# A change to a kernel

A Trainium2 kernel in raw Bass. Each change is traced through the code before it is run; then its result is given, and at the end why.

## The kernel

This version passes the check below. Parts that the changes do not touch are left out, as marked.

~~~python
from contextlib import ExitStack
import numpy as np
import concourse.bass as bass
from concourse import mybir
F32 = mybir.dt.float32
BF16 = mybir.dt.bfloat16
ALU = mybir.AluOpType
ACT = mybir.ActivationFunctionType
AX_X = mybir.AxisListType.X
P = 128
NB = 16
T = 256
QT = T // P
C = 128
H = 16
D = C // H
NK = 1601
# ... lines 18 to 23 left out
NE = 8
FF = 256
FT = FF // P
QUADS = 4
HQ = H // QUADS
PARTS = 3
TERMS = PARTS * PARTS * D
ROWS = TERMS + PARTS
# ... lines 32 to 35 left out
EPS_LN, EPS_NORM, EPS_Q = 1e-5, 1e-8, 1e-5
CHUNK = 512
CHUNKS = [(c * CHUNK, min(CHUNK, NK - c * CHUNK)) for c in range(4)]
# ... lines 39 to 44 stand in the diff
        self.tiles = KT if cross else QT
        self.maxima = HQ * QT * (4 if cross else 1)
        self.tile0, self.mx0, self.cross_number = tile0, mx0, cross_number
def plan():
    jobs, tile, mx, xn = [[], []], 0, 0, 0
    for layer in range(2):
        for quad in range(QUADS):
            for cross in ((True, False) if layer == 0 else (True,)):
                j = Job(cross, layer, quad, sum(map(len, jobs)), tile, mx, xn)
                jobs[layer].append(j)
                tile, mx, xn = tile + j.tiles, mx + j.maxima, xn + cross
    return jobs, tile, mx, xn
JOBS, TILES, MAXIMA, CROSSES = plan()
NJ = sum(map(len, JOBS))
assert TILES % P_RING == 0 and TILES % ST_RING == 0 and MAXIMA % MX_RING == 0 and NJ % 2 == 0
def share(job, slots, slot):
    return range(job.maxima * slot // slots, job.maxima * (slot + 1) // slots)
def misc_order():
    out = []
    def context(layer):
        for what in ("ctxT", "key", "val"):
            out.extend(f"{what}{layer}.{c}" for c in range(4))
    def attention(layer):
        jobs = JOBS[layer]
        out.append(f"nT{jobs[0].number}")
        for n, job in enumerate(jobs):
            for slot in range(job.tiles):
                if slot == 1 and n:
                    out.append(f"Y{jobs[n - 1].number}")
                if slot == min(4, job.tiles - 1) and n + 1 < len(jobs):
                    out.append(f"nT{jobs[n + 1].number}")
        out.append(f"Y{jobs[-1].number}")
        out.extend([f"yT{layer}", f"proj{layer}"])
    context(0)
    out.extend(["xT0", "qc0", "q0", "k0", "v0"])
    attention(0)
    out.extend(["a1T", "hid.0", "hid.1", "a2T.0", "a2T.1", "ffn"])
    context(1)
    out.extend(["xT1", "qc1"])
    attention(1)
    out.extend(["xT2", "router", "prT"])
    for e in range(NE):
        out.extend([f"gate{e}", f"up{e}", f"down{e}"])
    out.append("downb")
    return {name: n for n, name in enumerate(out)}
MISC = misc_order()
NM = len(MISC)
# ... lines 92 to 107 left out
def flamingo_gated_blocks(nc, w, x_d, ctx_d, out_d):
# ... lines 109 to 112 left out
    with ExitStack() as stack:
# ... lines 114 to 139 left out
        wide_b = sb("wide_b", [P, 2, HID])
# ... lines 141 to 151 left out
        gate = sb("gate", [P, NE, FF])
        up = sb("up", [P, NE, FF])
        down = sb("down", [P, NE * FT, C])
# ... lines 155 to 162 left out
        kpart = [sb(f"kpart{i}", [P, NK], BF16) for i in range(PARTS)]
# ... lines 164 to 171 left out
        qpart = sb("qpart", [P, 3, PARTS, T], BF16)
# ... lines 173 to 182 left out
        probs = sb("probs", [P, P_RING, HQ * T])
# ... lines 184 to 187 left out
        npart = sb("npart", [P, 2, QT, PARTS, HQ], BF16)
        nT = sb("nT", [PARTS * HQ, 2, T], BF16)
# ... lines 190 to 214 left out
        ST = [stack.enter_context(nc.psum_tensor(f"ST{i}", [P, 2 * CHUNK], F32)) for i in range(ST_RING)]
        MX = [stack.enter_context(nc.psum_tensor(f"MX{i}", [P, CHUNK], F32)) for i in range(MX_RING)]
# ... lines 217 to 223 left out
        misc_full = sem("misc_full")
        misc_free = sem("misc_free")
        ctx_in, x_in, stored = sem("ctx_in"), sem("x_in"), sem("stored")
        kparts_ready = sem("kparts_ready")
        kx_in = [sem(f"kx_in{g}") for g in range(QUADS)]
        q_in = [sem(f"q_in{i}") for i in range(4)]
        qparts_ready = sem("qparts_ready")
        quad_scored = sem("quad_scored")
        self_scored = sem("self_scored")
        mean_ready, rstd_ready, xn_ready = sem("mean_ready"), sem("rstd_ready"), sem("xn_ready")
        mx_full, mx_free = sem("mx_full"), sem("mx_free")
        nm_ready, nparts_ready = sem("nm_ready"), sem("nparts_ready")
        max_in = [sem(f"max_in{i}") for i in range(2)]
        st_full, exp_done, masked, probs_free = sem("st_full"), sem("exp_done"), sem("masked"), sem("probs_free")
        yt_ready, y_ready = sem("yt_ready"), sem("y_ready")
        xb_ready = sem("xb_ready")
# ... lines 240 to 250 stand in the diff
        def use(b, name):
            return NM * b + MISC[name] + 1
        loads = [
# ... lines 254 to 270 left out
            (gate[:, :, :], w["L1_ffn_gate_w"].rearrange("e d f -> d e f")),
            (up[:, :, :], w["L1_ffn_up_w"].rearrange("e d f -> d e f")),
            (down[:, :, :], w["L1_ffn_down_w"].rearrange("e (t p) d -> p (e t) d", p=P)),
# ... lines 274 to 277 left out
        LOADED = 16 * len(loads)
        POOL_SET, DVE_SET, ACT_SET, PE_SET = 9, 6, 4, 2
# ... lines 280 to 305 stand in the diff
                        for r in range(PARTS):
# ... lines 307 to 324 stand in the diff
                    for i in range(PARTS):
# ... lines 326 to 347 stand in the diff
                send_queries(b, 0, QX[0], False)
                send_queries(b, 1, QS, False)
                send_queries(b, 2, KS, True)
                for job in JOBS[0]:
                    send_maximum(b, job)
                load_context(b, 1)
                send_keys(b, 1)
# ... lines 355 to 364 stand in the diff
            g = nc.gpsimd
            link(g.memset(ident[:, :], 0.0))
# ... lines 367 to 386 left out
            pool.wait_ge(pool_set, POOL_SET)
            pool.wait_ge(loaded, LOADED)
# ... lines 389 to 400 stand in the diff
                g.tensor_tensor(rms[:, site, :], rms[:, site, :], minus_half[:, 0:QT], ALU.pow).then_inc(rms_ready, 1)
# ... lines 402 to 428 stand in the diff
                link(g.tensor_copy(npart[:, k, :, 1, :], nres[:, k, :, :]))
                g.tensor_tensor(npart[:, k, :, 2, :], nres[:, k, :, :], npart[:, k, :, 1, :],
# ... lines 431 to 437 stand in the diff
                    v = v.rearrange("p (j q) -> p j q", j=HQ)[:, :, 0:P]
                else:
                    v = v[:, 0:HQ * P].rearrange("p (j q) -> p j q", j=HQ)
                g.affine_select(out=v, in_=v, pattern=[[0, HQ], [1, P]], compare_op=ALU.is_ge, fill=0.0, base=0,
                                channel_multiplier=-1).then_inc(masked, 1)
            def attention(b, layer):
                jobs = JOBS[layer]
                split_maximum(b, jobs[0])
                split_maximum(b, jobs[1])
                for n, job in enumerate(jobs):
                    if not job.cross:
                        for t in range(job.tiles):
                            mask_probs(b, job, t)
                    if n + 2 < len(jobs):
# ... lines 452 to 461 stand in the diff
                g.tensor_tensor(xb[:, layer, :, :], src[:, :, :], bb, ALU.add).then_inc(xb_ready, 1)
            with pool.Fori(0, NB) as b:
# ... lines 464 to 467 left out
                for which in range(3):
                    split_queries(b, which)
                attention(b, 0)
                rsqrt_norm(b, 1)
                rsqrt_rms(b, 0)
                pool.wait_ge(sq_ready, b + 1)
                stand_alone(pool)
                g.tensor_scalar(h2[:, :, :], h2[:, :, :], act_s[:, 0:1], act_b[:, 0:1], ALU.mult,
                                ALU.add).then_inc(h2_ready, 1)
                rsqrt_rms(b, 1)
                split_keys(b, 1)
# ... lines 479 to 485 left out
        def _(act):
            a = nc.scalar
            link = Link(act, act_step, ACT_STEPS)
            act.sem_inc(exp_done, ST_RING)
# ... lines 490 to 503 left out
            link(a.mul(down[:, :, :], down[:, :, :], tf_half[:, 0:1]))
            a.mul(down_b[:, :], down_b[:, :], tf[0:NE, 1:2]).then_inc(act_set, 1)
# ... lines 506 to 522 stand in the diff
                    filled(b, f"val{layer}.{c}")
                    t0, rows = 4 * c, (P if c < 3 else TAIL)
                    t1 = min(t0 + 4, KT)
                    a.copy(VX[layer][0:rows, t0:t1, :, 0:D],
                           MS[0:rows, 0:(t1 - t0) * C].rearrange("p (t h d) -> p t h d", h=H, d=D)).then_inc(misc_free, 1)
            def turned(b, name, dst, src):
                filled(b, name)
# ... lines 530 to 549 stand in the diff
                turn_maximum(b, jobs[0])
                for n, job in enumerate(jobs):
                    for t in range(job.tiles):
# ... lines 553 to 560 stand in the diff
                            take_values(b, jobs[n - 1])
                        if t == min(4, job.tiles - 1) and n + 1 < len(jobs):
                            turn_maximum(b, jobs[n + 1])
                take_values(b, jobs[-1])
            with act.Fori(0, NB) as b:
# ... lines 566 to 568 left out
                queries(b, 0, "qc0", 0)
                queries(b, 1, "q0", 1)
# ... lines 571 to 584 stand in the diff
                for t in range(QT):
                    turned(b, f"a2T.{t}", a2T[:, t, :, :], MSB[:, 0:HID].rearrange("p (k q) -> p k q", k=HT))
                context(b, 1)
                turned(b, "xT1", xnT[:, 1, :], MS[:, 0:T])
                queries(b, 3, "qc1", 3)
# ... lines 590 to 596 stand in the diff
                    filled(b, f"gate{e}")
                    for t in range(FT):
# ... lines 599 to 601 left out
                    last.then_inc(misc_free, 1)
                link.end_turn()
        @block.vector
        def _(dve):
            v = nc.vector
            link = Link(dve, dve_step, DVE_STEPS)
            dve.sem_inc(mx_free, MX_RING)
# ... lines 609 to 627 left out
            def layer_norm(b, site, src):
                for t in range(QT):
                    s = v.bn_stats(stats[:, site, t, :], src[:, t, :])
                link(s)
                stand_alone(dve)
# ... lines 633 to 646 stand in the diff
                else:
                    t = n % QT
                    keys = (t + 1) * P
                    stand_alone(dve)
                    ins = v.tensor_tensor_reduce(out=mxs[:, 0:keys], in0=bank[:, 0:keys], in1=causal[:, 2 * P - keys:2 * P],
                                                 scale=1.0, scalar=LOWEST, op0=ALU.add, op1=ALU.max,
# ... lines 653 to 663 stand in the diff
                                    negate=True).then_inc(nm_ready, 1)
                else:
# ... lines 666 to 672 stand in the diff
                v.tensor_tensor(dst[:, :, job.quad * HQ:(job.quad + 1) * HQ, :], y[:, :, :, 0:D],
                                rden[:, :, :].unsqueeze(3).broadcast_to([P, QT, HQ, D]), ALU.mult).then_inc(misc_free, 1)
            def attention(b, layer):
                jobs = JOBS[layer]
                for job in jobs[0:2]:
                    for n in range(job.maxima):
                        maximum(b, job, n)
                    negate_maximum(b, job)
                for n, job in enumerate(jobs):
                    for t in range(job.tiles):
                        if n + 2 < len(jobs):
                            for m in share(jobs[n + 2], job.tiles, t):
                                maximum(b, jobs[n + 2], m)
                        if t == 1 and n:
                            divide(b, jobs[n - 1])
                    if n + 2 < len(jobs):
# ... lines 689 to 699 stand in the diff
                link(v.reciprocal(qs[:, site, :], amax[:, site, :]))
                link(v.tensor_scalar(qs[:, site, :], qs[:, site, :], 127.0, None, ALU.mult))
                back = wstat[:, 0:1] if site == 0 else ma2t[:, 0:1]
                v.tensor_scalar(dq[:, site, :], amax[:, site, :], 1.0 / 127.0, back, ALU.mult, ALU.mult)
                for t in range(QT):
                    s = v.tensor_scalar(xh[:, t, :], xh[:, t, :], qs[:, site, t:t + 1], MAGIC, ALU.mult, ALU.add)
# ... lines 706 to 719 stand in the diff
                src = pr
                for n in range(2):
# ... lines 722 to 731 left out
                link(v.tensor_tensor(pr[:, :, :], pr[:, :, :], hot[:, 0, :, :], ALU.mult))
                link(v.tensor_reduce(r1[:, 1, :], pr[:, :, :], AX_X, ALU.add))
# ... lines 734 to 799 stand in the diff
        @block.tensor
        def _(pe):
            t_ = nc.tensor
            pe.sem_inc(probs_free, P_RING)
            pe.sem_inc(quad_scored, QUADS)
# ... lines 805 to 815 left out
            t_.transpose(ST[1][:, CHUNK:CHUNK + 2 * NE * FT], bias_rows[:, :],
                         ident[0:2 * NE * FT, 0:2 * NE * FT]).then_inc(pe_set, 1)
# ... lines 818 to 826 stand in the diff
                    for t in range(4 * c, min(4 * c + 4, KT)):
                        n = P if t < FULL else TAIL
                        last = t_.transpose(MS[0:CC, (t % 4) * P:(t % 4) * P + n], ctx[0:n, t * CC:(t + 1) * CC], ident[0:n, 0:n])
                    last.then_inc(misc_full, 1)
                for c, (at, n) in enumerate(CHUNKS):
                    open_misc(b, f"key{layer}.{c}")
                    t_.matmul(MS[:, 0:n], wck[layer][:, :], ctxT[:, at:at + n], start=True, stop=True).then_inc(misc_full, 1)
                for c in range(len(CHUNKS)):
# ... lines 835 to 839 left out
                    last.then_inc(misc_full, 1)
            def turn_tokens(b, name, src):
                for t in range(QT):
                    last = t_.transpose(MS[:, t * P:(t + 1) * P], src[:, t, :], ident[:, :])
                last.then_inc(misc_full, 1)
            def by_channel(b, name, weight, site):
                open_misc(b, name)
                t_.matmul(MS[:, 0:T], weight[:, :], xnT[:, site, :], start=True, stop=True).then_inc(misc_full, 1)
            def maximum(b, job, n):
# ... lines 849 to 860 stand in the diff
                    rhs = KX[0:TERMS, h, at:at + keys]
                else:
                    j, t = n // QT, n % QT
                    h, keys, q = job.quad * HQ + j, (t + 1) * P, QS
                    rhs = KS[0:TERMS, h, 0:keys]
# ... lines 866 to 872 stand in the diff
                                        npart[:, job.number % 2, t, :, :].rearrange("p r h -> p (r h)"), ident_b[:, :])
                last.then_inc(misc_full, 1)
# ... lines 875 to 882 stand in the diff
                        n, lo, q, keys = (P if t < FULL else TAIL), 0, QX[job.layer], KX
                    else:
                        n, lo, q, keys = P, t * P, QS, KS
                    last = t_.matmul(ST[k % ST_RING][0:n, j * (T - lo):(j + 1) * (T - lo)], keys[:, h, t * P:t * P + n],
                                     q[:, h, lo:T], start=True, stop=True)
                last.then_inc(st_full, 1)
# ... lines 889 to 899 stand in the diff
                for j in range(HQ):
                    h = job.quad * HQ + j
                    last = t_.matmul(PV[32 * j:32 * j + D + 1, lo:T], vals[0:n, t, h, :],
                                     probs[0:n, k % P_RING, j * (T - lo):(j + 1) * (T - lo)],
                                     start=(t == 0), stop=(t == job.tiles - 1))
                    if t == job.tiles - 1 and j == 0:
                        last.then_inc(quad_scored if job.cross else self_scored, 1)
# ... lines 907 to 913 stand in the diff
            def attention(b, layer):
                jobs = JOBS[layer]
                for job in jobs[0:2]:
                    for n in range(job.maxima):
                        maximum(b, job, n)
                turn_maximum(b, jobs[0])
                before = None
                for n, job in enumerate(jobs):
                    for t in range(job.tiles):
                        score(b, job, t)
                        if before is not None:
                            values(b, *before)
                        before = (job, t)
                        if n + 2 < len(jobs):
                            for m in share(jobs[n + 2], job.tiles, t):
# ... lines 929 to 931 left out
                        if t == min(4, job.tiles - 1) and n + 1 < len(jobs):
                            turn_maximum(b, jobs[n + 1])
                values(b, *before)
# ... lines 935 to 941 stand in the diff
                    last = t_.matmul(MS[:, t * C:(t + 1) * C], yT[:, t * P:(t + 1) * P], (wo1 if layer else wp0)[:, :],
                                     start=True, stop=True)
                last.then_inc(misc_full, 1)
# ... lines 945 to 951 stand in the diff
                by_channel(b, "k0", wk0, 0)
                open_misc(b, "v0")
                for t in range(QT):
                    last = t_.matmul(MS[:, t * C:(t + 1) * C], xnT[:, 0, t * P:(t + 1) * P], wv0[:, :], start=True, stop=True)
# ... lines 956 to 962 stand in the diff
                for t in range(QT):
                    open_misc(b, f"hid.{t}")
# ... lines 965 to 971 stand in the diff
                open_misc(b, "ffn")
                for t in range(QT):
                    for k in range(HT):
                        last = t_.matmul(MS[:, t * C:(t + 1) * C], a2T[:, t, k, :], t2T[:, k, :], start=(k == 0),
                                         stop=(k == HT - 1))
# ... lines 977 to 988 stand in the diff
                    last = t_.matmul(MS[:, t * NE:(t + 1) * NE], xnT[:, 2, t * P:(t + 1) * P], rwT[:, :], start=True, stop=True)
                last.then_inc(misc_full, 1)
# ... lines 991 to 993 left out
                last.then_inc(misc_full, 1)
                for e in range(NE):
                    for name, weight in (("gate", gate), ("up", up)):
# ... lines 997 to 1000 left out
                        last.then_inc(misc_full, 1)
                    open_misc(b, f"down{e}")
                    for t in range(QT):
                        for f in range(FT):
                            last = t_.matmul(MS[:, t * C:(t + 1) * C], hh[:, f, t * P:(t + 1) * P],
                                             down[:, e * FT + f, :], start=(f == 0), stop=(f == FT - 1))
                    last.then_inc(misc_full, 1)
                open_misc(b, "downb")
                for t in range(QT):
                    last = t_.matmul(MS[:, t * C:(t + 1) * C], prT[:, t * P:(t + 1) * P], down_b[:, :], start=True, stop=True)
                last.then_inc(misc_full, 1)
# ... lines 1012 to 1034 left out
~~~

## The check

Each version is built for the chip and then run in the instruction-level simulator with its race detector on. The run must end, and the outputs must be finite and agree with the reference within bounds. A version can fail by a data race, a semaphore race, a deadlock, NaN or inf, wrong values, a read of memory that it has not written, or a refusal by the build. The simulator fills memory that was never written with NaN and refuses most reads of bytes that still belong to an earlier tile.

## Change 1, to the kernel above

~~~diff
--- before.py
+++ after.py
@@ -39,6 +39,7 @@
 MXW = [401, 401, 401, 398]
 MX0 = [0, 401, 802, 1203]
 P_RING, ST_RING, MX_RING = 2, 2, 2
+BASE = 1
 class Job:
     def __init__(self, cross, layer, quad, number, tile0, mx0, cross_number):
         self.cross, self.layer, self.quad, self.number = cross, layer, quad, number
@@ -240,11 +241,16 @@
         ssq_ready, rms_ready = sem("ssq_ready"), sem("rms_ready")
         a1_ready, a2_ready, sq_ready, h2_ready = sem("a1_ready"), sem("a2_ready"), sem("sq_ready"), sem("h2_ready")
         lg_ready, e_ready, wts_ready = sem("lg_ready"), sem("e_ready"), sem("wts_ready")
+        counted = [misc_full, misc_free, ctx_in, x_in, stored, kparts_ready, *kx_in, *q_in, qparts_ready, quad_scored,
+                   self_scored, mean_ready, rstd_ready, xn_ready, mx_full, mx_free, nm_ready, nparts_ready, *max_in,
+                   st_full, exp_done, masked, probs_free, yt_ready, y_ready, xb_ready, ssq_ready, rms_ready, a1_ready,
+                   a2_ready, sq_ready, h2_ready, lg_ready, e_ready, wts_ready]
         key_rows = nc.dram_tensor("key_rows", [2, PARTS, P, NK], BF16, kind="Internal").ap()
         query_rows = nc.dram_tensor("query_rows", [4, PARTS, P, T], BF16, kind="Internal").ap()
         max_rows = nc.dram_tensor("max_rows", [2, PARTS * HQ, T], BF16, kind="Internal").ap()
         key_out, max_out = sem("key_out"), [sem(f"max_out{i}") for i in range(2)]
         q_out = [sem(f"q_out{i}") for i in range(4)]
+        counted += [key_out, *max_out, *q_out]
         block = stack.enter_context(nc.Block())
         def stand_alone(eng):
             eng.sem_inc(passed, 1)
@@ -280,26 +286,28 @@
         SENT = 16 * PARTS * PARTS
         @block.sync
         def _(sp):
+            for s in counted:
+                sp.sem_inc(s, BASE)
             for dst, src in loads:
                 sp.dma_start(dst, src).then_inc(loaded, 16)
             sp.wait_ge(pool_set, POOL_SET)
             def load_context(b, layer):
-                sp.wait_ge(misc_full, use(b, "ctxT0.3") if layer else NM * b)
+                sp.wait_ge(misc_full, (use(b, "ctxT0.3") if layer else NM * b) + BASE)
                 stand_alone(sp)
                 sp.dma_start(ctx[:, 0:FULL * CC], ctx_main[b]).then_inc(ctx_in, 16)
                 sp.dma_start(ctx[0:TAIL, FULL * CC:KT * CC], ctx_tail[b]).then_inc(ctx_in, 16)
             def send_keys(b, layer):
-                sp.wait_ge(kparts_ready, len(CHUNKS) * (2 * b + layer + 1))
+                sp.wait_ge(kparts_ready, len(CHUNKS) * (2 * b + layer + 1) + BASE)
                 stand_alone(sp)
                 for g in range(QUADS):
-                    sp.wait_ge(kx_in[g], SENT * (2 * b + layer))
+                    sp.wait_ge(kx_in[g], SENT * (2 * b + layer) + BASE)
                     stand_alone(sp)
                 for i in range(PARTS):
                     sp.dma_start(key_rows[layer, i], kpart[i][:, :]).then_inc(key_out, 16)
-                sp.wait_ge(key_out, 16 * PARTS * (2 * b + layer + 1))
+                sp.wait_ge(key_out, 16 * PARTS * (2 * b + layer + 1) + BASE)
                 stand_alone(sp)
                 for g in range(QUADS):
-                    sp.wait_ge(quad_scored, CROSSES * b + layer * QUADS + g + 1)
+                    sp.wait_ge(quad_scored, CROSSES * b + layer * QUADS + g + 1 + BASE)
                     stand_alone(sp)
                     for i in range(PARTS):
                         src = key_rows[layer, i, g * HQ * D:(g + 1) * HQ * D, :].rearrange("(h d) n -> d h n", d=D)
@@ -307,18 +315,18 @@
                             row = (i * PARTS + r) * D
                             sp.dma_start(KX[row:row + D, g * HQ:(g + 1) * HQ, :], src).then_inc(kx_in[g], 16)
             def send_queries(b, which, dst, key_side):
-                sp.wait_ge(qparts_ready, 4 * b + which + 1)
-                stand_alone(sp)
-                sp.wait_ge(q_in[which], SENT * b)
+                sp.wait_ge(qparts_ready, 4 * b + which + 1 + BASE)
+                stand_alone(sp)
+                sp.wait_ge(q_in[which], SENT * b + BASE)
                 stand_alone(sp)
                 sp.dma_start(query_rows[which].rearrange("r p n -> p r n"), qpart[:, which % 3, :, :]).then_inc(q_out[which], 16)
-                sp.wait_ge(q_out[which], 16 * b + 16)
+                sp.wait_ge(q_out[which], 16 * b + 16 + BASE)
                 stand_alone(sp)
                 if which in (1, 2):
-                    sp.wait_ge(self_scored, QUADS * b)
+                    sp.wait_ge(self_scored, QUADS * b + BASE)
                     stand_alone(sp)
                 else:
-                    sp.wait_ge(quad_scored, CROSSES * b + (QUADS if which == 3 else 0))
+                    sp.wait_ge(quad_scored, (CROSSES * b + (QUADS if which == 3 else 0)) + BASE)
                     stand_alone(sp)
                 for j in range(PARTS):
                     src = query_rows[which, j].rearrange("(h d) n -> d h n", d=D)
@@ -326,22 +334,22 @@
                         row = ((j * PARTS + i) if key_side else (i * PARTS + j)) * D
                         sp.dma_start(dst[row:row + D, :, :], src).then_inc(q_in[which], 16)
             def send_maximum(b, job):
-                sp.wait_ge(misc_free, use(b, f"nT{job.number}"))
+                sp.wait_ge(misc_free, use(b, f"nT{job.number}") + BASE)
                 stand_alone(sp)
                 k, before = job.number % 2, NJ // 2 * b + job.number // 2
                 q = QX[job.layer] if job.cross else QS
-                sp.wait_ge(max_in[k], 16 * before)
+                sp.wait_ge(max_in[k], 16 * before + BASE)
                 stand_alone(sp)
                 sp.dma_start(max_rows[k], nT[:, k, :]).then_inc(max_out[k], 16)
-                sp.wait_ge(max_out[k], 16 * before + 16)
+                sp.wait_ge(max_out[k], 16 * before + 16 + BASE)
                 stand_alone(sp)
                 sp.dma_start(q[TERMS:ROWS, job.quad * HQ:(job.quad + 1) * HQ, :],
                              max_rows[k].rearrange("(r h) n -> r h n", h=HQ)).then_inc(max_in[k], 16)
             with sp.Fori(0, NB) as b:
                 load_context(b, 0)
-                sp.wait_ge(xb_ready, 2 * b)
-                stand_alone(sp)
-                sp.wait_ge(xn_ready, 4 * b)
+                sp.wait_ge(xb_ready, 2 * b + BASE)
+                stand_alone(sp)
+                sp.wait_ge(xn_ready, 4 * b + BASE)
                 stand_alone(sp)
                 sp.dma_start(x0[:, :, :], x_v[b]).then_inc(x_in, 16)
                 send_keys(b, 0)
@@ -355,10 +363,10 @@
                 send_queries(b, 3, QX[1], False)
                 for job in JOBS[1]:
                     send_maximum(b, job)
-                sp.wait_ge(misc_free, use(b, "downb"))
+                sp.wait_ge(misc_free, use(b, "downb") + BASE)
                 stand_alone(sp)
                 sp.dma_start(out_v[b], acc[:, :, :]).then_inc(stored, 16)
-            sp.wait_ge(stored, 16 * NB)
+            sp.wait_ge(stored, 16 * NB + BASE)
         @block.gpsimd
         def _(pool):
             link = Link(pool, pool_step, POOL_STEPS, lambda: stand_alone(pool))
@@ -389,12 +397,12 @@
             pool.wait_ge(act_set, ACT_SET)
             pool.wait_ge(dve_set, DVE_SET)
             def rsqrt_norm(b, site):
-                pool.wait_ge(mean_ready, 4 * b + site + 1)
+                pool.wait_ge(mean_ready, 4 * b + site + 1 + BASE)
                 stand_alone(pool)
                 link(g.tensor_scalar(rstd[:, site, :], mv[:, site, :, 1], EPS_LN, 1.0, ALU.add, ALU.mult))
                 g.tensor_tensor(rstd[:, site, :], rstd[:, site, :], minus_half[:, 0:QT], ALU.pow).then_inc(rstd_ready, 1)
             def rsqrt_rms(b, site):
-                pool.wait_ge(ssq_ready, 2 * b + site + 1)
+                pool.wait_ge(ssq_ready, 2 * b + site + 1 + BASE)
                 stand_alone(pool)
                 link(g.tensor_scalar(rms[:, site, :], ssq[:, site, :], 1.0 / (HID if site else C), EPS_NORM,
                                      ALU.mult, ALU.add))
@@ -402,27 +410,27 @@
             def split_keys(b, layer):
                 for c, (at, n) in enumerate(CHUNKS):
                     s = slice(at, at + n)
-                    pool.wait_ge(misc_free, use(b, f"key{layer}.{c}"))
+                    pool.wait_ge(misc_free, use(b, f"key{layer}.{c}") + BASE)
                     stand_alone(pool)
                     link(g.tensor_tensor(kres[:, 0:n], kf[:, 0:n], kpart[0][:, s], ALU.subtract))
                     link(g.tensor_copy(kpart[1][:, s], kres[:, 0:n]))
                     g.tensor_tensor(kpart[2][:, s], kres[:, 0:n], kpart[1][:, s], ALU.subtract).then_inc(kparts_ready, 1)
-                    pool.wait_ge(kparts_ready, len(CHUNKS) * (2 * b + layer) + c + 1)
+                    pool.wait_ge(kparts_ready, len(CHUNKS) * (2 * b + layer) + c + 1 + BASE)
                     stand_alone(pool)
             def split_queries(b, which):
-                pool.wait_ge(misc_free, use(b, ("qc0", "q0", "k0", "qc1")[which]))
+                pool.wait_ge(misc_free, use(b, ("qc0", "q0", "k0", "qc1")[which]) + BASE)
                 stand_alone(pool)
                 w = which % 3
                 link(g.tensor_tensor(qres[:, :], qf[:, which % 2, :], qpart[:, w, 0, :], ALU.subtract))
                 link(g.tensor_copy(qpart[:, w, 1, :], qres[:, :]))
                 g.tensor_tensor(qpart[:, w, 2, :], qres[:, :], qpart[:, w, 1, :], ALU.subtract).then_inc(qparts_ready, 1)
-                pool.wait_ge(qparts_ready, 4 * b + which + 1)
+                pool.wait_ge(qparts_ready, 4 * b + which + 1 + BASE)
                 stand_alone(pool)
             def split_maximum(b, job):
                 k = job.number % 2
-                pool.wait_ge(nm_ready, NJ * b + job.number + 1)
+                pool.wait_ge(nm_ready, NJ * b + job.number + 1 + BASE)
                 stand_alone(pool)
-                pool.wait_ge(misc_full, use(b, f"nT{job.number - 2}") if job.number >= 2 else NM * b)
+                pool.wait_ge(misc_full, (use(b, f"nT{job.number - 2}") if job.number >= 2 else NM * b) + BASE)
                 stand_alone(pool)
                 link(g.tensor_copy(npart[:, k, :, 0, :], nm[:, k, :, :]))
                 link(g.tensor_tensor(nres[:, k, :, :], nm[:, k, :, :], npart[:, k, :, 0, :], ALU.subtract))
@@ -431,7 +439,7 @@
                                 ALU.subtract).then_inc(nparts_ready, 1)
             def mask_probs(b, job, t):
                 k = job.tile0 + t
-                pool.wait_ge(exp_done, TILES * b + k + 1 + ST_RING)
+                pool.wait_ge(exp_done, TILES * b + k + 1 + ST_RING + BASE)
                 stand_alone(pool)
                 v = probs[:, k % P_RING, :]
                 if t == 0:
@@ -452,10 +460,10 @@
                         split_maximum(b, jobs[n + 2])
             def residual_bias(b, layer):
                 if layer == 0:
-                    pool.wait_ge(x_in, 16 * b + 16)
+                    pool.wait_ge(x_in, 16 * b + 16 + BASE)
                     stand_alone(pool)
                 else:
-                    pool.wait_ge(misc_free, use(b, "ffn"))
+                    pool.wait_ge(misc_free, use(b, "ffn") + BASE)
                     stand_alone(pool)
                 src = x2 if layer else x0
                 bb = bp[layer][:, :].unsqueeze(1).broadcast_to([P, QT, C])
@@ -506,17 +514,17 @@
             a.mul(ma2t[:, :], wstat[:, 1:2], tf[:, 0:1]).then_inc(act_set, 1)
             act.wait_ge(act_set, ACT_SET)
             def filled(b, name):
-                act.wait_ge(misc_full, use(b, name))
+                act.wait_ge(misc_full, use(b, name) + BASE)
             def context(b, layer):
                 for c, (at, n) in enumerate(CHUNKS):
                     filled(b, f"ctxT{layer}.{c}")
                     a.copy(ctxT[0:CC, at:at + n], MS[0:CC, 0:n]).then_inc(misc_free, 1)
                 for c, (at, n) in enumerate(CHUNKS):
                     filled(b, f"key{layer}.{c}")
-                    act.wait_ge(kparts_ready, len(CHUNKS) * (2 * b + layer) + c)
+                    act.wait_ge(kparts_ready, len(CHUNKS) * (2 * b + layer) + c + BASE)
                     if c == 0:
                         for g in range(QUADS):
-                            act.wait_ge(kx_in[g], SENT * (2 * b + layer))
+                            act.wait_ge(kx_in[g], SENT * (2 * b + layer) + BASE)
                     a.copy(kf[:, 0:n], MS[:, 0:n])
                     a.copy(kpart[0][:, at:at + n], MS[:, 0:n]).then_inc(misc_free, 1)
                 for c in range(len(CHUNKS)):
@@ -530,20 +538,20 @@
                 a.copy(dst, src).then_inc(misc_free, 1)
             def queries(b, which, name, bias):
                 filled(b, name)
-                act.wait_ge(qparts_ready, 4 * b + max(which - 1, 0))
-                act.wait_ge(q_in[which], SENT * b)
+                act.wait_ge(qparts_ready, 4 * b + max(which - 1, 0) + BASE)
+                act.wait_ge(q_in[which], SENT * b + BASE)
                 if which in (0, 3):
-                    act.wait_ge(q_in[3 - which], SENT * (b + (which == 3)))
+                    act.wait_ge(q_in[3 - which], SENT * (b + (which == 3)) + BASE)
                 v = bias_col[:, bias:bias + 1]
                 a.activation(qf[:, which % 2, :], MS[:, 0:T], ACT.Identity, bias=v)
                 a.activation(qpart[:, which % 3, 0, :], MS[:, 0:T], ACT.Identity, bias=v).then_inc(misc_free, 1)
             def turn_maximum(b, job):
                 filled(b, f"nT{job.number}")
-                act.wait_ge(max_in[job.number % 2], 16 * (NJ // 2 * b + job.number // 2))
+                act.wait_ge(max_in[job.number % 2], 16 * (NJ // 2 * b + job.number // 2) + BASE)
                 a.copy(nT[:, job.number % 2, :], MSB[0:PARTS * HQ, 0:T]).then_inc(misc_free, 1)
             def take_values(b, job):
-                act.wait_ge(probs_free, TILES * b + job.tile0 + job.tiles + P_RING)
-                act.wait_ge(misc_full, use(b, f"Y{job.number - 2}") if job.number >= 2 else NM * b)
+                act.wait_ge(probs_free, TILES * b + job.tile0 + job.tiles + P_RING + BASE)
+                act.wait_ge(misc_full, (use(b, f"Y{job.number - 2}") if job.number >= 2 else NM * b) + BASE)
                 a.copy(yt[:, job.number % 2, :], PV[:, 0:T]).then_inc(yt_ready, 1)
             def attention(b, layer):
                 jobs = JOBS[layer]
@@ -553,8 +561,8 @@
                         k = job.tile0 + t
                         rows = TAIL if job.cross and t == FULL else P
                         cols = HQ * T if job.cross or t == 0 else HQ * P
-                        act.wait_ge(st_full, TILES * b + k + 1)
-                        act.wait_ge(probs_free, TILES * b + k + 1)
+                        act.wait_ge(st_full, TILES * b + k + 1 + BASE)
+                        act.wait_ge(probs_free, TILES * b + k + 1 + BASE)
                         a.activation(probs[0:rows, k % P_RING, 0:cols], ST[k % ST_RING][0:rows, 0:cols],
                                      ACT.Exp).then_inc(exp_done, 1)
                         if t == 0 and n:
@@ -571,14 +579,14 @@
                 queries(b, 2, "k0", 2)
                 attention(b, 0)
                 turned(b, "yT0", yT[:, :], MS[:, 0:T])
-                act.wait_ge(xn_ready, 4 * b + 2)
+                act.wait_ge(xn_ready, 4 * b + 2 + BASE)
                 for t in range(QT):
                     sq = a.activation(h2[:, t, 0:C], xn[:, 1, t, :], ACT.Square, accum_out=ssq[:, 0, t:t + 1])
                 sq.then_inc(ssq_ready, 1)
                 turned(b, "a1T", a1T[:, :], MSB[:, 0:T])
-                act.wait_ge(misc_free, use(b, "hid.1"))
+                act.wait_ge(misc_free, use(b, "hid.1") + BASE)
                 a.activation(h2[:, :, :], hr[:, :, :], ACT.Square).then_inc(sq_ready, 1)
-                act.wait_ge(h2_ready, b + 1)
+                act.wait_ge(h2_ready, b + 1 + BASE)
                 for t in range(QT):
                     sq = a.activation(hr[:, t, :], h2[:, t, :], ACT.Square, accum_out=ssq[:, 1, t:t + 1])
                 sq.then_inc(ssq_ready, 1)
@@ -590,7 +598,7 @@
                 attention(b, 1)
                 turned(b, "yT1", yT[:, :], MS[:, 0:T])
                 turned(b, "xT2", xnT[:, 2, :], MS[:, 0:T])
-                act.wait_ge(lg_ready, b + 1)
+                act.wait_ge(lg_ready, b + 1 + BASE)
                 a.activation(lg[:, :, :], lg[:, :, :], ACT.Exp).then_inc(e_ready, 1)
                 turned(b, "prT", prT, MS[0:NE, 0:T])
                 for e in range(NE):
@@ -633,14 +641,14 @@
                 for t in range(QT):
                     s = v.bn_aggr(mv[:, site, t, :], stats[:, site, t, :])
                 s.then_inc(mean_ready, 1)
-                dve.wait_ge(rstd_ready, 4 * b + site + 1)
+                dve.wait_ge(rstd_ready, 4 * b + site + 1 + BASE)
                 for t in range(QT):
                     s = v.tensor_scalar(xn[:, site % 2, t, :], src[:, t, :], mv[:, site, t, 0:1], rstd[:, site, t:t + 1],
                                         ALU.subtract, ALU.mult)
                 s.then_inc(xn_ready, 1)
             def maximum(b, job, n):
                 k = job.mx0 + n
-                dve.wait_ge(mx_full, MAXIMA * b + k + 1)
+                dve.wait_ge(mx_full, MAXIMA * b + k + 1 + BASE)
                 bank = MX[k % MX_RING]
                 if job.cross:
                     ins = v.reduce_max(mx[:, job.number % 2, n:n + 1], bank[:, 0:MXW[n % 4]], AX_X)
@@ -653,11 +661,11 @@
                                                  accum_out=mx[:, job.number % 2, n:n + 1])
                 ins.then_inc(mx_free, 1)
                 if not job.cross:
-                    dve.wait_ge(mx_free, MAXIMA * b + k + 1 + MX_RING)
+                    dve.wait_ge(mx_free, MAXIMA * b + k + 1 + MX_RING + BASE)
             def negate_maximum(b, job):
                 k = job.number % 2
-                dve.wait_ge(mx_free, MAXIMA * b + job.mx0 + job.maxima + MX_RING)
-                dve.wait_ge(nparts_ready, NJ * b + max(job.number - 1, 0))
+                dve.wait_ge(mx_free, MAXIMA * b + job.mx0 + job.maxima + MX_RING + BASE)
+                dve.wait_ge(nparts_ready, NJ * b + max(job.number - 1, 0) + BASE)
                 out = nm[:, k, :, :].rearrange("p t h -> p h t")
                 if job.cross:
                     v.tensor_reduce(out, mx[:, k, :].rearrange("p (h t c) -> p h t c", h=HQ, t=QT), AX_X, ALU.max,
@@ -666,7 +674,7 @@
                     v.tensor_scalar(out, mx[:, k, 0:HQ * QT].rearrange("p (h t) -> p h t", t=QT), -1.0, None,
                                     ALU.mult).then_inc(nm_ready, 1)
             def divide(b, job):
-                dve.wait_ge(misc_full, use(b, f"Y{job.number}"))
+                dve.wait_ge(misc_full, use(b, f"Y{job.number}") + BASE)
                 y = MS[:, 0:QT * P].rearrange("p (t j r) -> p t j r", t=QT, j=HQ)
                 link(v.reciprocal(rden[:, :, :], y[:, :, :, D]))
                 dst = yx[job.layer] if job.cross else ys
@@ -689,11 +697,11 @@
                         negate_maximum(b, jobs[n + 2])
                 divide(b, jobs[-1])
             def project(b, layer, dst):
-                dve.wait_ge(misc_full, use(b, f"proj{layer}"))
-                dve.wait_ge(xb_ready, 2 * b + layer + 1)
+                dve.wait_ge(misc_full, use(b, f"proj{layer}") + BASE)
+                dve.wait_ge(xb_ready, 2 * b + layer + 1 + BASE)
                 v.tensor_tensor(dst[:, :, :], MS[:, 0:T].rearrange("p (t c) -> p t c", t=QT), xb[:, layer, :, :],
                                 ALU.add).then_inc(misc_free, 1)
-                dve.wait_ge(misc_free, use(b, f"proj{layer}"))
+                dve.wait_ge(misc_free, use(b, f"proj{layer}") + BASE)
             def quantise(b, site, xh, q, ready):
                 link(v.tensor_reduce(amax[:, site, :], xh, AX_X, ALU.max, apply_absolute_value=True))
                 link(v.tensor_scalar(amax[:, site, :], amax[:, site, :], EPS_Q, None, ALU.max))
@@ -706,14 +714,14 @@
                 link(s)
                 v.tensor_scalar(q, xh, MAGIC, None, ALU.subtract).then_inc(ready, 1)
             def route(b):
-                dve.wait_ge(misc_full, use(b, "router"))
+                dve.wait_ge(misc_full, use(b, "router") + BASE)
                 L = MS[:, 0:QT * NE].rearrange("p (t e) -> p t e", t=QT)
                 def wide(ap):
                     return ap.unsqueeze(2).broadcast_to([P, QT, NE])
                 index = index_score[:, :].unsqueeze(1).broadcast_to([P, QT, NE])
                 link(v.tensor_reduce(r1[:, 0, :], L, AX_X, ALU.max))
                 v.tensor_tensor(lg[:, :, :], L, wide(r1[:, 0, :]), ALU.subtract).then_inc(lg_ready, 1)
-                dve.wait_ge(e_ready, b + 1)
+                dve.wait_ge(e_ready, b + 1 + BASE)
                 link(v.tensor_reduce(r1[:, 1, :], lg[:, :, :], AX_X, ALU.add))
                 link(v.reciprocal(r1[:, 2, :], r1[:, 1, :]))
                 link(v.tensor_tensor(pr[:, :, :], lg[:, :, :], wide(r1[:, 2, :]), ALU.mult))
@@ -734,66 +742,66 @@
                 link(v.tensor_scalar(r1[:, 1, :], r1[:, 1, :], 1e-9, None, ALU.add))
                 link(v.reciprocal(r1[:, 2, :], r1[:, 1, :]))
                 v.tensor_tensor(wts[:, :, :], pr[:, :, :], wide(r1[:, 2, :]), ALU.mult).then_inc(misc_free, 1)
-                dve.wait_ge(misc_free, use(b, "router"))
+                dve.wait_ge(misc_free, use(b, "router") + BASE)
             with dve.Fori(0, NB) as b:
                 link.start_turn(b)
-                dve.wait_ge(x_in, 16 * b + 16)
+                dve.wait_ge(x_in, 16 * b + 16 + BASE)
                 layer_norm(b, 0, x0)
-                dve.wait_ge(misc_full, use(b, "v0"))
+                dve.wait_ge(misc_full, use(b, "v0") + BASE)
                 for t in range(QT):
                     s = v.tensor_tensor(VS[:, t, :, 0:D], MS[:, t * C:(t + 1) * C].rearrange("p (h d) -> p h d", d=D),
                                         bv0[:, :].rearrange("p (h d) -> p h d", d=D), ALU.add)
                 s.then_inc(misc_free, 1)
                 attention(b, 0)
-                dve.wait_ge(misc_free, use(b, f"Y{JOBS[0][-1].number}"))
+                dve.wait_ge(misc_free, use(b, f"Y{JOBS[0][-1].number}") + BASE)
                 v.tensor_tensor(yx[0][:, :, :, :], yx[0][:, :, :, :], ys[:, :, :, :], ALU.add).then_inc(y_ready, 1)
                 project(b, 0, x1)
                 layer_norm(b, 1, x1)
-                dve.wait_ge(rms_ready, 2 * b + 1)
+                dve.wait_ge(rms_ready, 2 * b + 1 + BASE)
                 for t in range(QT):
                     s = v.scalar_tensor_tensor(out=xh1[:, t, :], in0=xn[:, 1, t, :], scalar=rms[:, 0, t:t + 1],
                                                in1=nw1[:, :], op0=ALU.mult, op1=ALU.mult)
                 link(s)
                 quantise(b, 0, xh1[:, :, :], a1[:, :, :], a1_ready)
                 for t in range(QT):
-                    dve.wait_ge(misc_full, use(b, f"hid.{t}"))
+                    dve.wait_ge(misc_full, use(b, f"hid.{t}") + BASE)
                     v.tensor_scalar(hr[:, t, :], MS[:, :], 0.0, dq[:, 0, t:t + 1], ALU.max, ALU.mult).then_inc(misc_free, 1)
-                dve.wait_ge(rms_ready, 2 * b + 2)
+                dve.wait_ge(rms_ready, 2 * b + 2 + BASE)
                 for t in range(QT):
                     s = v.scalar_tensor_tensor(out=hr[:, t, :], in0=h2[:, t, :], scalar=rms[:, 1, t:t + 1],
                                                in1=nw2[:, :], op0=ALU.mult, op1=ALU.mult)
                 link(s)
                 quantise(b, 1, hr[:, :, :], a2[:, :, :], a2_ready)
-                dve.wait_ge(misc_full, use(b, "ffn"))
+                dve.wait_ge(misc_full, use(b, "ffn") + BASE)
                 for t in range(QT):
                     s = v.scalar_tensor_tensor(out=x2[:, t, :], in0=MS[:, t * C:(t + 1) * C], scalar=dq[:, 1, t:t + 1],
                                                in1=x1[:, t, :], op0=ALU.mult, op1=ALU.add)
                 s.then_inc(misc_free, 1)
-                dve.wait_ge(misc_free, use(b, "ffn"))
+                dve.wait_ge(misc_free, use(b, "ffn") + BASE)
                 layer_norm(b, 2, x2)
                 attention(b, 1)
                 project(b, 1, x3)
                 layer_norm(b, 3, x3)
                 route(b)
                 for e in range(NE):
-                    dve.wait_ge(misc_free, use(b, f"gate{e}"))
+                    dve.wait_ge(misc_free, use(b, f"gate{e}") + BASE)
                     link(v.scalar_tensor_tensor(out=tg, in0=tg, scalar=1.0, in1=gb,
                                                 op0=ALU.add, op1=ALU.mult))
-                    dve.wait_ge(misc_full, use(b, f"up{e}"))
+                    dve.wait_ge(misc_full, use(b, f"up{e}") + BASE)
                     for t in range(FT):
                         n = NE * FT + e * FT + t
                         s = v.scalar_tensor_tensor(out=hh[:, t, :], in0=MS[:, t * T:(t + 1) * T],
                                                    scalar=bias_gu[:, n:n + 1], in1=tg[:, t, :], op0=ALU.add, op1=ALU.mult)
                     s.then_inc(misc_free, 1)
-                    dve.wait_ge(misc_full, use(b, f"down{e}"))
+                    dve.wait_ge(misc_full, use(b, f"down{e}") + BASE)
                     src = acc if e else x3
                     for t in range(QT):
                         s = v.scalar_tensor_tensor(out=acc[:, t, :], in0=MS[:, t * C:(t + 1) * C],
                                                    scalar=wts[:, t, e:e + 1], in1=src[:, t, :], op0=ALU.mult, op1=ALU.add)
                     s.then_inc(misc_free, 1)
-                    dve.wait_ge(misc_free, use(b, f"down{e}"))
-                dve.wait_ge(misc_full, use(b, "downb"))
-                dve.wait_ge(stored, 16 * b)
+                    dve.wait_ge(misc_free, use(b, f"down{e}") + BASE)
+                dve.wait_ge(misc_full, use(b, "downb") + BASE)
+                dve.wait_ge(stored, 16 * b + BASE)
                 v.tensor_tensor(acc[:, :, :], MS[:, 0:T].rearrange("p (t c) -> p t c", t=QT), acc[:, :, :],
                                 ALU.add).then_inc(misc_free, 1)
                 link.end_turn()
@@ -818,9 +826,9 @@
             pe.wait_ge(dve_set, DVE_SET)
             pe.wait_ge(act_set, ACT_SET)
             def open_misc(b, name):
-                pe.wait_ge(misc_free, NM * b + MISC[name])
+                pe.wait_ge(misc_free, NM * b + MISC[name] + BASE)
             def context(b, layer):
-                pe.wait_ge(ctx_in, 32 * (2 * b + layer + 1))
+                pe.wait_ge(ctx_in, 32 * (2 * b + layer + 1) + BASE)
                 for c in range(len(CHUNKS)):
                     open_misc(b, f"ctxT{layer}.{c}")
                     stand_alone(pe)
@@ -849,12 +857,12 @@
                 k = job.mx0 + n
                 if n == 0:
                     if job.cross:
-                        pe.wait_ge(kx_in[job.quad], SENT * (2 * b + job.layer + 1))
-                        pe.wait_ge(q_in[3 if job.layer else 0], SENT * b + SENT)
+                        pe.wait_ge(kx_in[job.quad], SENT * (2 * b + job.layer + 1) + BASE)
+                        pe.wait_ge(q_in[3 if job.layer else 0], SENT * b + SENT + BASE)
                     elif job.quad == 0:
-                        pe.wait_ge(q_in[1], SENT * b + SENT)
-                        pe.wait_ge(q_in[2], SENT * b + SENT)
-                pe.wait_ge(mx_free, MAXIMA * b + k + 1)
+                        pe.wait_ge(q_in[1], SENT * b + SENT + BASE)
+                        pe.wait_ge(q_in[2], SENT * b + SENT + BASE)
+                pe.wait_ge(mx_free, MAXIMA * b + k + 1 + BASE)
                 if job.cross:
                     j, t, c = n // (QT * 4), n // 4 % QT, n % 4
                     h, keys, at, q = job.quad * HQ + j, MXW[c], MX0[c], QX[job.layer]
@@ -866,7 +874,7 @@
                 t_.matmul(MX[k % MX_RING][:, 0:keys], q[0:TERMS, h, t * P:(t + 1) * P], rhs, start=True,
                           stop=True).then_inc(mx_full, 1)
             def turn_maximum(b, job):
-                pe.wait_ge(nparts_ready, NJ * b + job.number + 1)
+                pe.wait_ge(nparts_ready, NJ * b + job.number + 1 + BASE)
                 open_misc(b, f"nT{job.number}")
                 for t in range(QT):
                     last = t_.transpose(MSB[0:PARTS * HQ, t * P:(t + 1) * P],
@@ -875,8 +883,8 @@
             def score(b, job, t):
                 k = job.tile0 + t
                 if t == 0:
-                    pe.wait_ge(max_in[job.number % 2], 16 * (NJ // 2 * b + job.number // 2 + 1))
-                pe.wait_ge(exp_done, TILES * b + k + 1)
+                    pe.wait_ge(max_in[job.number % 2], 16 * (NJ // 2 * b + job.number // 2 + 1) + BASE)
+                pe.wait_ge(exp_done, TILES * b + k + 1 + BASE)
                 for j in range(HQ):
                     h = job.quad * HQ + j
                     if job.cross:
@@ -889,11 +897,11 @@
             def values(b, job, t):
                 k = job.tile0 + t
                 if t == 0:
-                    pe.wait_ge(yt_ready, NJ * b + job.number)
+                    pe.wait_ge(yt_ready, NJ * b + job.number + BASE)
                 if job.cross:
-                    pe.wait_ge(exp_done, TILES * b + k + 1 + ST_RING)
+                    pe.wait_ge(exp_done, TILES * b + k + 1 + ST_RING + BASE)
                 else:
-                    pe.wait_ge(masked, QUADS * QT * b + job.quad * QT + t + 1)
+                    pe.wait_ge(masked, QUADS * QT * b + job.quad * QT + t + 1 + BASE)
                 n = TAIL if job.cross and t == FULL else P
                 lo = 0 if job.cross else t * P
                 vals = VX[job.layer] if job.cross else VS
@@ -907,7 +915,7 @@
                 last.then_inc(probs_free, 1)
             def turn_values(b, job):
                 open_misc(b, f"Y{job.number}")
-                pe.wait_ge(yt_ready, NJ * b + job.number + 1)
+                pe.wait_ge(yt_ready, NJ * b + job.number + 1 + BASE)
                 for t in range(QT):
                     last = t_.transpose(MS[:, t * P:(t + 1) * P], yt[:, job.number % 2, t * P:(t + 1) * P], ident[:, :])
                 last.then_inc(misc_full, 1)
@@ -935,7 +943,7 @@
                 turn_values(b, jobs[-1])
                 open_misc(b, f"yT{layer}")
                 if layer == 0:
-                    pe.wait_ge(y_ready, b + 1)
+                    pe.wait_ge(y_ready, b + 1 + BASE)
                 turn_tokens(b, f"yT{layer}", yx[layer][:, :, :, :].rearrange("p t h d -> p t (h d)"))
                 open_misc(b, f"proj{layer}")
                 for t in range(QT):
@@ -945,7 +953,7 @@
             with pe.Fori(0, NB) as b:
                 context(b, 0)
                 open_misc(b, "xT0")
-                pe.wait_ge(xn_ready, 4 * b + 1)
+                pe.wait_ge(xn_ready, 4 * b + 1 + BASE)
                 turn_tokens(b, "xT0", xn[:, 0, :, :])
                 by_channel(b, "qc0", wcq0, 0)
                 by_channel(b, "q0", wq0, 0)
@@ -956,7 +964,7 @@
                 last.then_inc(misc_full, 1)
                 attention(b, 0)
                 open_misc(b, "a1T")
-                pe.wait_ge(a1_ready, b + 1)
+                pe.wait_ge(a1_ready, b + 1 + BASE)
                 for t in range(QT):
                     last = t_.transpose(MSB[:, t * P:(t + 1) * P], a1[:, t, :], ident_b[:, :])
                 last.then_inc(misc_full, 1)
@@ -965,7 +973,7 @@
                     t_.matmul(MS[:, :], a1T[:, t * P:(t + 1) * P], t1T[:, :], start=True, stop=True).then_inc(misc_full, 1)
                 for t in range(QT):
                     open_misc(b, f"a2T.{t}")
-                    pe.wait_ge(a2_ready, b + 1)
+                    pe.wait_ge(a2_ready, b + 1 + BASE)
                     for k in range(HT):
                         last = t_.transpose(MSB[:, k * P:(k + 1) * P], a2[:, t, k * P:(k + 1) * P], ident_b[:, :])
                     last.then_inc(misc_full, 1)
@@ -977,12 +985,12 @@
                 last.then_inc(misc_full, 1)
                 context(b, 1)
                 open_misc(b, "xT1")
-                pe.wait_ge(xn_ready, 4 * b + 3)
+                pe.wait_ge(xn_ready, 4 * b + 3 + BASE)
                 turn_tokens(b, "xT1", xn[:, 0, :, :])
                 by_channel(b, "qc1", wq1, 1)
                 attention(b, 1)
                 open_misc(b, "xT2")
-                pe.wait_ge(xn_ready, 4 * b + 4)
+                pe.wait_ge(xn_ready, 4 * b + 4 + BASE)
                 turn_tokens(b, "xT2", xn[:, 1, :, :])
                 open_misc(b, "router")
                 for t in range(QT):
~~~

### Trace

1. The hunks, in order.
- `BASE = 1` is added.
- A list `counted` collects 44 semaphores, from `misc_full` to `wts_ready`; `key_out`, both `max_out` and the four `q_out` are appended.
- The sync block gains `for s in counted: sp.sem_inc(s, BASE)` ahead of the weight loads.
- Sync: waits in `load_context`, `send_keys`, `send_queries`, `send_maximum`, the loop and the final `stored` wait get `+ BASE`.
- Pool: waits in `rsqrt_norm`, `rsqrt_rms`, `split_keys`, `split_queries`, `split_maximum`, `mask_probs`, `residual_bias` get `+ BASE`.
- Act: `filled`, `context`, `queries`, `turn_maximum`, `take_values`, `attention` and the loop waits get `+ BASE`.
- Vector: `layer_norm`, `maximum`, `negate_maximum`, `divide`, `project`, `route` and the loop waits get `+ BASE`.
- Tensor: `open_misc`, `context`, `maximum`, `turn_maximum`, `score`, `values`, `turn_values`, `attention` and the loop waits get `+ BASE`.
- No buffer, shape, bank or operand changes.

2. Is a semaphore seeded twice, or raised without a seed? Each name appears once in `counted`. Every raised wait names a semaphore in the list, including `key_out`, `max_out[k]` and `q_out[which]`. The setup semaphores `loaded`, `pool_set`, `act_set`, `dve_set`, `pe_set` and `passed` are neither seeded nor raised. The final `stored` wait asks 16·16 + 1 = 257 and receives 1 + 256. No raised wait lacks its count.

3. Is a seeded semaphore waited on at its old value? The printed Pool loop holds `pool.wait_ge(sq_ready, b + 1)`, outside every hunk, with no `BASE`. `sq_ready` is in `counted`. Its one printed producer is `a.activation(h2[:, :, :], hr[:, :, :], ACT.Square).then_inc(sq_ready, 1)`, once per batch.

4. Values of `sq_ready` by trip.
- b = 0: the seed gives 1, the wait asks 1. It is met before Act has squared anything.
- b = 1: seed plus one Square gives 2, the wait asks 2. It is met by batch 0's Square.
- b = 7: value 8 after batch 6, the wait asks 8.
- b = 15: value 16 after batch 14, the wait asks 16.
On every trip the wait is met one Square early.

5. Is the seed itself ordered before that wait, or could the value 1 come from either incrementer? The `sem_inc` lines run on the sync sequencer before the first `sp.dma_start(dst, src).then_inc(loaded, 16)`. Pool passes `pool.wait_ge(loaded, LOADED)` before its loop. The seed is therefore in place before Pool reaches `sq_ready`, and at b = 0 the wait is met by the seed alone. Act's later increment takes the value from 1 to 2, above a threshold already reached. The wait has a single, known satisfier; it has lost its link to the Square.

6. What does Pool do after the wait? `g.tensor_scalar(h2[:, :, :], h2[:, :, :], act_s[:, 0:1], act_b[:, 0:1], ALU.mult, ALU.add).then_inc(h2_ready, 1)` reads and writes all of `h2`. Does an earlier Pool wait still place it after the Square? The wait before it is in `rsqrt_rms(b, 0)`: `pool.wait_ge(ssq_ready, 2 * b + site + 1 + BASE)`, value 2 at b = 0. That is met by the last of the site-0 activations, `a.activation(h2[:, t, 0:C], xn[:, 1, t, :], ACT.Square, accum_out=ssq[:, 0, t:t + 1])`. Those come before the full Square in Act's program, so they order nothing about it.

7. How far away is the full Square at that point? Act first runs `turned(b, "a1T", ...)`, then `act.wait_ge(misc_free, use(b, "hid.1") + BASE)`. The chain is: Pool's `rms_ready` increment, Vector's `dve.wait_ge(rms_ready, 2 * b + 1 + BASE)`, `quantise`, `a1_ready`, the `a1T` transposes, the two `hid` matmuls, the two `hr` writes. Pool issues its `tensor_scalar` on `h2` directly after the instruction that increments `rms_ready`. It runs long before the Square.

8. Does anything order the Square after Pool's access instead? The chain of step 7 starts from the completion of the `rms` instruction, which precedes the `h2` instruction. `h2_ready` is waited on by Act only after the Square: `act.wait_ge(h2_ready, b + 1 + BASE)`, value 2 at b = 0. So Pool's read and write of `h2` and Act's write of `h2` have no semaphore between them in either direction. The Trainium skill, page "Trainium Architecture — The Big Picture", states that engines synchronise only through semaphores and that unsynchronised access to the same memory is a hazard. This is a data race on SBUF in batch 0.

9. Could an unwritten read come first? At b = 0 the site-0 activations have written only columns 0 to 127 of each `h2[:, t, :]`. Pool reads the whole width, `HID`. The value of `HID` and the allocation of `h2` are left out, as is whether `h2` shares bytes with something written earlier, such as `wide_b` of shape `[P, 2, HID]`. An unwritten read of the columns beyond 128 is possible and cannot be settled from the printed lines. The missing order does not depend on them.

10. What follows numerically? The Square later overwrites `h2`, the raised `h2_ready` wait is already met, and the scale `act_s` and bias `act_b` are lost. Values would be wrong wherever that scale is not 1 or that bias not 0, later than the race. No deadlock arises, since the unraised wait only passes early.

11. Seeds against other engines' setup increments. `act.sem_inc(exp_done, ST_RING)`, `dve.sem_inc(mx_free, MX_RING)`, `pe.sem_inc(probs_free, P_RING)` and `pe.sem_inc(quad_scored, QUADS)` are unordered against the sync seeds. Can a wait be met by a partial sum? First `exp_done` wait: `TILES * b + k + 1 + BASE` = 2, against a total of 3. Tensor reaches it after `pe.wait_ge(act_set, ACT_SET)` and after `ctx_in`, a DMA that sync issues after its seeds, so both contributions are in. `mx_free` (asks 2 of 3) is covered likewise by `pe.wait_ge(dve_set, DVE_SET)`. `probs_free` on Act follows `st_full`, which comes from Tensor after its own seed. For `quad_scored`, sync asks 2 to 5 in `send_keys(0, 0)` after `kparts_ready` reached 5, which descends from Tensor's `key0` matmuls. Each first wait sees both seeds.

12. DMA semaphores now start at 1. The Trainium skill, page "DMA: Bandwidth & Descriptors", says a DMA semaphore should be 0 at first use and waited on in multiples of 16. `ctx_in` is now waited at 33, `x_in` at 17, `kx_in` at 145. Each still needs every increment of 16 on top of the seed, so completion is counted in full. A refusal on this rule remains possible; whether the build enforces it, the Trainium skill does not say.

13. Left-out waits. `wts_ready` is seeded with no printed wait or increment, and lines 464 to 467 and 991 to 993 are left out.

14. Weighing. The certain fault is `pool.wait_ge(sq_ready, b + 1)`, met by the seed on every schedule, which leaves Pool's `tensor_scalar` on `h2` unordered with Act's Square from batch 0. A semaphore race ranks lower because the seed is ordered before the wait; an unwritten read of the upper columns of `h2` and a refusal over seeded DMA semaphores are possible but rest on unseen lines or behaviour. The version is expected to fail with a data race on `h2`.

Verdict before the run: it fails with a data race (chance of passing: 3 in 100).

### Result

The version read memory that it had not written, or went out of bounds.

~~~text
RuntimeError: Attempt to read data for sbuf tensor wide_b (id: 36) accessed memory that's partially uninitialized
~~~

## Trying a fix

Steps 3 to 9 found this: `pool.wait_ge(sq_ready, b + 1)` kept its old count. The message's `wide_b` is likely the storage of `h2`, read before the Square filled its upper columns, as step 9 feared. The repair must add `BASE` to this wait.

~~~diff
--- before.py
+++ after.py
@@ -479,5 +479,5 @@
                 rsqrt_norm(b, 1)
                 rsqrt_rms(b, 0)
-                pool.wait_ge(sq_ready, b + 1)
+                pool.wait_ge(sq_ready, b + 1 + BASE)
                 stand_alone(pool)
                 g.tensor_scalar(h2[:, :, :], h2[:, :, :], act_s[:, 0:1], act_b[:, 0:1], ALU.mult,
~~~

At b = 0 the wait now asks 2, which needs the seed and Act's full Square, so Pool reads `h2` only after it is written. Act raises `sq_ready` before it waits on `h2_ready`, so no cycle forms. No other printed wait on a seeded semaphore lacks `BASE`. A wait in the left-out lines, or the seeds sharing counts with `ACT`, Vector and Tensor increments, is the remaining risk, and it is small. Chance of passing: 91 in 100.

The patched version passed the check.

The run confirms that raising this one wait ends the unwritten read and that no other fault stops the check; the patched version was not run on a chip. It cures the fault, restores only the order that the change lost and gives up no part of the change. That `wide_b` is the storage of `h2` is a guess at left-out lines, marked "likely", and the pass does not prove it.

## Why change 1 failed

The message gives the deciding rule: a read like Pool's here, if it covers unwritten bytes, stops the run when it executes, here before the Square, the second access of the racing pair, has run. Before the change `sq_ready` started at 0, so the same wait needed the Square's increment, and the Square writes all of `h2`. A chip would be harmed (not run) wherever the scale is not 1 or the bias not 0: the Square overwrites Pool's result, and the scale and bias are lost.

The trace in hindsight. Steps 3 to 8 found the faulty wait. Step 14 ranked its effects wrongly: it called the unwritten read "possible" and the race certain. Step 7 had already shown that Pool's instruction "runs long before the Square". A race needs both accesses; Pool's read executes first, so any unwritten byte in it is met first. Step 14 assumed that the certainty of the race meant it came earliest.

Step 9 left the width open, yet printed lines bound it: `hr[:, t, :]` is filled from the whole of `MS[:, :]`, which elsewhere holds `MS[:, 0:n]` with n = 512, and the Square maps `hr` onto `h2`. So `h2` is wider than C = 128. Only an earlier write in left-out lines stayed open, and none is printed.

Step 12 left a refusal over DMA semaphores that start at 1 open. The patched version keeps those seeds and passed, so this check does not refuse them. Step 12 also softened the rule to "should": the Trainium skill, page "DMA: Bandwidth & Descriptors", says that a DMA semaphore must be 0 at its first DMA use. The pass does not show that the seeds are safe on a chip.

Step 1 miscounts: the first list holds 42 semaphores, not 44, and 49 with the seven appended.

To carry over. When a change lets a wait pass early and the released instruction reads a buffer, list which bytes have been written by then. If the skipped producer is the first writer of any byte that is read, the read executes before that producer, and it is one of the reads that the simulator refuses, the unwritten read is met before the race.
